# A change to a kernel

A Trainium2 kernel in raw Bass. Each change is traced through the code before it is run; then its result is given, and at the end why.

## The inputs

From the reference program:

~~~python
kernel_name = 'mk_metaformer_d1_conv_nhwc128_r4_95fa12'
_drawn_inputs = setup_inputs
def setup_inputs(seed: int=0):
    np.random.seed(seed)
    _w = jnp.asarray
    def _rec_inputs():
        import jax
        import jax.numpy as jnp
        _gk = jax.random.key(seed)
        x = -0.000125 + 0.9999 * jax.random.normal(jax.random.fold_in(_gk, 1), (16, 32, 32, 32), jnp.float32)
        return x
    x = _rec_inputs()
    def _L0_conv_setup():
        import jax, jax.numpy as jnp
        import numpy as np
        N, C, H, W = (16, 32, 32, 32)
        key = jax.random.key(seed)
        ks = jax.random.split(key, 11)
        u = lambda k, shape: jax.random.uniform(k, shape, jnp.float32, 0.1, 0.9)
        return {'x': jax.random.normal(ks[0], (N, C, H, W), jnp.float32), 'Wq': jax.random.normal(ks[1], (C, C), jnp.float32) / np.float32(np.sqrt(C)), 'Wk': jax.random.normal(ks[2], (C, C), jnp.float32) / np.float32(np.sqrt(C)), 'Wv': jax.random.normal(ks[3], (C, C), jnp.float32) / np.float32(np.sqrt(C)), 'rq': u(ks[4], (C, H, H)), 'rk': u(ks[5], (C, H, H)), 'rv': u(ks[6], (C, H, H)), 'Gq': u(ks[7], (1,)), 'Gk': u(ks[8], (1,)), 'Gv1': u(ks[9], (1,)), 'Gv2': u(ks[10], (1,))}
    _L0_conv_all = _L0_conv_setup()
    _L0_conv_in = {k: v for k, v in _L0_conv_all.items() if k in ('Wq', 'Wk', 'Wv', 'rq', 'rk', 'rv', 'Gq', 'Gk', 'Gv1', 'Gv2')}
    del _L0_conv_all
    def _L0_ffn_setup():
        import jax, jax.numpy as jnp
        import numpy as np
        BN_EPS = 1e-05
        key = jax.random.key(seed)
        k1, k2, k3 = jax.random.split(key, 3)
        B, T, I, H = (16, 512, 32, 32)
        x = jax.random.normal(k1, (B, T, I), dtype=jnp.float32)
        W = jax.random.normal(k2, (H, I), dtype=jnp.float32) * (1.0 / np.sqrt(I))
        V = jnp.linalg.qr(jax.random.normal(k3, (H, H), dtype=jnp.float32))[0]
        gamma = jnp.ones((H,), dtype=jnp.float32)
        beta = jnp.zeros((H,), dtype=jnp.float32)
        return {'x': x, 'W': W, 'V': V, 'gamma': gamma, 'beta': beta}
    _L0_ffn_all = _L0_ffn_setup()
    _L0_ffn_in = {k: v for k, v in _L0_ffn_all.items() if k in ('W', 'V', 'gamma', 'beta')}
    del _L0_ffn_all
    return {'x': x, 'L0_conv_Wq': _L0_conv_in['Wq'], 'L0_conv_Wk': _L0_conv_in['Wk'], 'L0_conv_Wv': _L0_conv_in['Wv'], 'L0_conv_rq': _L0_conv_in['rq'], 'L0_conv_rk': _L0_conv_in['rk'], 'L0_conv_rv': _L0_conv_in['rv'], 'L0_conv_Gq': _L0_conv_in['Gq'], 'L0_conv_Gk': _L0_conv_in['Gk'], 'L0_conv_Gv1': _L0_conv_in['Gv1'], 'L0_conv_Gv2': _L0_conv_in['Gv2'], 'L0_ffn_W': _L0_ffn_in['W'], 'L0_ffn_V': _L0_ffn_in['V'], 'L0_ffn_gamma': _L0_ffn_in['gamma'], 'L0_ffn_beta': _L0_ffn_in['beta']}
def setup_inputs(seed=0):
    import zlib
    import numpy as np
    out = dict(_drawn_inputs(seed))
    spreads = {'L0_ffn_gamma': (1.0, 0.6), 'L0_ffn_beta': (0.0, 0.456)}
    factors = {'L0_conv_rq': 3.801, 'L0_conv_rk': 6.431}
    for name, (base, spread) in spreads.items():
        noise = np.random.default_rng([zlib.crc32(name.encode()), seed]).standard_normal(out[name].shape)
        drawn = base * np.exp(spread * noise) if base else spread * noise
        out[name] = jnp.asarray(drawn.astype(out[name].dtype))
    for name, factor in factors.items():
        out[name] = (out[name] * factor).astype(out[name].dtype)
    return out
~~~

## The kernel

This version passes the check below. Parts that the changes do not touch are left out, as marked.

~~~python
from contextlib import ExitStack
import concourse.bass as bass
from concourse import mybir
P = 128
G = 4
Q = 4
C = 32
COLS = Q * C * C
IMG = C * C
BANK = 512
ROWS = 4
STREAMS = 4
SEG = C // STREAMS
GROUPS = SEG // ROWS
UNITS = 2 * Q
HALF = C // 2
PIECES4 = C // ROWS
CHUNKS = 4
RUN = 2
# ... lines 20 to 22 left out
LN_PARTS = [(0, 0, 16), (0, 16, 16), (1, 0, 32), (2, 0, 32), (3, 0, 32)]
ON_DVE = [(0, 3), (1, 1), (1, 3), (2, 1), (2, 3)]
PIECES = [(0, 4), (4, 2), (6, 2)]
# ... lines 26 to 36 left out
def metaformer_kernel(nc, x, Wq, Wk, Wv, rq, rk, rv, Gq, Gk, Gv1, Gv2, W, V, gamma, beta, out):
    d = float(C) ** 0.5
    x_dram = x.rearrange("(q g) c i j -> q (g c) (i j)", g=G)
    out_dram = out.rearrange("(q g) c i j -> (g c) q (i j)", g=G)
    with ExitStack() as ctx:
        def sb(name, shape, dt=F32):
            return ctx.enter_context(nc.sbuf_tensor(name, shape, dt))
        def sem(name):
            return ctx.enter_context(nc.semaphore(name))
        spread4 = sb("spread4", [P, Q, G, IMG])
        xin = sb("xin", [P, Q, C, C])
        y_tile = sb("y_tile", [P, COLS])
        u_tile = sb("u_tile", [P, COLS])
        v_tile = sb("v_tile", [P, COLS])
# ... lines 51 to 58 stand in the diff
        x2 = u_tile[:, :].rearrange("p (q i j) -> p q i j", q=Q, i=C)
        x2n = y_tile[:, :].rearrange("p (q i j) -> p q i j", q=Q, i=C)
        result = x2n
        v_t = v_tile[:, :].rearrange("p (j g c) -> p j g c", j=C, g=G)
        states = v_tile[:, :].rearrange("p (i q c) -> p i q c", i=C, q=Q)
        rel = rel_tile[:, :].rearrange("p (b g i j) -> p b g i j", b=2, g=G, i=HALF)
# ... lines 65 to 71 stand in the diff
        r_in = att_tile[0:2 * C, 0:IMG]
        rv_in = att_tile[:, IMG:2 * IMG]
        rv_s = att_tile[:, 2 * IMG:3 * IMG].rearrange("p (i h) -> p i h", i=C)
        back = xin[:, :, :, :].rearrange("p q i j -> p (q i j)")
        square = sb("square", [P, 2, IMG])
        stat = sb("stat", [P, 4, Q, C])
        soft = sb("soft", [P, 2, CHUNKS, C])
        stat2 = sb("stat2", [P, 4, UNITS, HALF])
        warm = sb("warm", [P, 2, STREAMS, Q, C + 1])
        wsmall = sb("wsmall", [P, 5, C])
        wturned = sb("wturned", [P, 3, C])
        m_fac = sb("m_fac", [P, C])
        w_bd = sb("w_bd", [P, 3, P])
        r_fac = sb("r_fac", [P, C, C])
        rv_t = sb("rv_t", [P, C, C])
# ... lines 87 to 92 left out
        blank = sb("blank", [P, BANK], BF16)
        bn = sb("bn", [P, UNITS, 6])
# ... lines 95 to 100 left out
        bn_eps = sb("bn_eps", [P, 1])
        table_load = sb("table_load", [P, 1])
        diff = square[:, :, :].rearrange("p b (k m) -> p (b k) m", k=2)
        agreed = sb("agreed", [P, 1])
        diffsum = sb("diffsum", [P, 1])
        repeat_flag = sb("repeat_flag", [1, 1], I32)
        ps = ctx.enter_context(nc.psum_tensor("ps", [P, 8, BANK], F32))
        names = """x_in0 x_in1 x_in2 x_in3 x_in4 wqk_in w_in r_in_s rv_in gates_in gates2_in affine_in zeros average_set
        spread_zero0 spread_zero1 spread_zero2 spread_zero3 y_in0 y_in1 y_in2 y_in3 att_in0 att_in1
        nought_set eps1_set eps2_set bn_eps_set ones_set blank_set turned wv_set w_spread
        m_product m_set w_set r_product r_ready rv_scaled rv_set
# ... lines 112 to 118 stand in the diff
        diff_d diff_sum agreed agree_count flag
        f_marked f_start f_seeded f_preact f_state f_turned""".split()
        S = {n: sem(n) for n in names}
        block = ctx.enter_context(nc.Block())
        def bank(k):
            return ps[:, k, :]
        def group(g):
            return slice(C * g, C * (g + 1))
        SCORE_A, SCORE_B = 2, 0
        SIDE = [6, 7]
        R_BANK = 0
        EARLY_BANKS = [0, 1, 6, 7]
        EARLY = len(EARLY_BANKS)
        WSUM_BANK = [0, 4]
        WX_BANK = [2, 3]
        def wait_y(eng, q):
            if q in (1, 2):
                eng.wait_ge(S["y_ready_pool"], q)
# ... lines 137 to 152 stand in the diff
            return t[:, HALF * (k // Q):HALF * (k // Q + 1), k % Q, :]
        def side_bank(n):
            return bank(SIDE[n % 2])
        def ln_scale(eng, n, done):
            q, row, k = LN_PARTS[n]
            eng.tensor_tensor(y[:, q, row:row + k, :], centred[:, q, row:row + k, :],
                              stat[:, 3, q, row:row + k].unsqueeze(2).broadcast_to([P, k, C]),
                              ALU.mult).then_inc(S[done], 1)
        def round_row(t):
            return (t - WARM) % SEG
# ... lines 163 to 185 left out
        for t in range(1, ROUNDS):
            if t == 1 or round_row(t) % ROWS == 0:
# ... lines 188 to 190 left out
        def rec_bank(t, r):
            return 2 * r + round_row(t) // ROWS
        def rec_slot(t, r):
            k = round_row(t) % ROWS
            return ps[:, rec_bank(t, r), P * k:P * (k + 1)]
        def seed_place(n, r):
            t, k = SEEDS[n]
            row, at = SEG * r + round_row(t), round_row(t) % ROWS
            return (bank(rec_bank(t, r))[:, P * at:P * (at + k)],
                    wx[:, row:row + k, :].rearrange("p i m -> p (i m)"))
# ... lines 201 to 203 left out
        def wait_seeded(eng, n, r):
            if (n, r) in ACT_SEEDED:
                eng.wait_ge(S["seeded_act"], ACT_SEEDED.index((n, r)) + 1)
            else:
                eng.wait_ge(S["seeded"], DVE_SEEDED.index((n, r)) + 1)
# ... lines 209 to 211 left out
        def wait_added(eng, n, r):
            for own in (True, False):
                before = [k for k, a in enumerate([a for a in ADDS if added_on_dve(*a) == own]) if a[1] == r and a[0] <= n]
                if before:
                    eng.wait_ge(S["added_dve"] if own else S["added_pool"], before[-1] + 1)
        @block.sync
        def _(sp):
            def load_x(n):
                q, row, k = LN_PARTS[n]
                sp.dma_start(xin[:, q, row:row + k, :].rearrange("p i j -> p (i j)"),
                             x_dram[q][:, C * row:C * (row + k)]).then_inc(S[f"x_in{n}"], 16)
            def load_small(k, w, done):
                sp.dma_start(wsmall[:, k, :], bass.AP(w.tensor, 0, [[0, G], [C, C], [1, C]])).then_inc(S[done], 16)
# ... lines 225 to 240 stand in the diff
            load_small(4, Wq, "wqk_in")
            load_x(2)
            load_x(3)
            load_x(4)
            for k, a in enumerate((rq, rk)):
                sp.dma_start(r_in[group(k), :], a.rearrange("c h i -> c (h i)")).then_inc(S["r_in_s"], 16)
            load_gate(0, Gq, "gates_in")
            load_gate(1, Gk, "gates_in")
            load_small(0, Wv, "w_in")
            load_small(1, W, "w_in")
# ... lines 251 to 253 left out
            for k, a in enumerate((gamma, beta)):
                sp.dma_start(affine[:, k:k + 1], bass.AP(a.tensor, 0, [[0, G], [1, C], [1, 1]])).then_inc(S["affine_in"], 16)
# ... lines 256 to 259 left out
            for g in range(G):
                sp.dma_start(rv_in[group(g), :], rv.rearrange("c h i -> c (h i)")).then_inc(S["rv_in"], 16)
            for n in range(CHUNKS):
                spread_att(n)
            for n, row, k in STORES:
                for r in order(WARM):
                    wait_added(sp, n, r)
                    rows = slice(SEG * r + row, SEG * r + row + k)
                    sp.dma_start(out_dram[:, :, C * rows.start:C * rows.stop],
                                 result[:, :, rows, :].rearrange("p q i j -> p q (i j)")).then_inc(S["stored"], 16)
            sp.wait_ge(S["flag"], 1)
            repeat = sp.value_load(repeat_flag[0:1, 0:1], min_val=0, max_val=1)
            with sp.If(repeat == 1):
                sp.wait_ge(S["f_turned"], 2 * STREAMS * GROUPS)
                sp.dma_start(out_dram, result[:, :, :, :].rearrange("p q i j -> p q (i j)")).then_inc(S["stored"], 16)
                sp.wait_ge(S["stored"], STORED + 16)
            sp.wait_ge(S["stored"], STORED)
        def turn_back(row, k, r):
            rows = slice(SEG * r + row, SEG * r + row + k)
            at = P * (SEG * r + row)
            return nc.vector.transpose(back[:, at:at + P * k].rearrange("p (q i j) -> p i q j", q=Q, i=k),
                                       states[:, rows, :, :])
        def add_back(eng, row, k, r):
            rows = slice(SEG * r + row, SEG * r + row + k)
            at = P * (SEG * r + row)
            return eng.tensor_tensor(result[:, :, rows, :], back[:, at:at + P * k].rearrange("p (q i j) -> p q i j", q=Q, i=k),
                                     x2[:, :, rows, :], ALU.add)
        @block.gpsimd
        def _(pool):
            nc.gpsimd.memset(nought[:, :], 0.0).then_inc(S["nought_set"], 1)
            nc.gpsimd.memset(ln1_eps[:, :], LN1_EPS).then_inc(S["eps1_set"], 1)
            nc.gpsimd.memset(spread4[:, 0, 2:4, :], 0.0).then_inc(S["spread_zero0"], 1)
            nc.gpsimd.memset(spread4[:, 2, :, :], 0.0).then_inc(S["spread_zero2"], 1)
            nc.gpsimd.memset(spread4[:, 3, 0:2, :], 0.0).then_inc(S["spread_zero3"], 1)
            def ln_centre(n):
                q = LN_PARTS[n][0]
                pool.wait_ge(S["ln_sum"], n + 1)
                nc.gpsimd.tensor_scalar(stat[:, 1, q, :], stat[:, 0, q, :], 1.0 / C, None, ALU.mult).then_inc(S["ln_mean"], 1)
                pool.wait_ge(S["ln_mean"], q)
                nc.gpsimd.tensor_tensor(centred[:, q, :, :], xin[:, q, :, :], stat[:, 1, q, :].unsqueeze(2).broadcast_to([P, C, C]),
                                        ALU.subtract).then_inc(S["ln_centred"], 1)
            ln_centre(2)
            nc.gpsimd.memset(spread4[:, 3, 2:4, :], 0.0).then_inc(S["spread_zero3"], 1)
# ... lines 303 to 312 left out
            for g in range(G):
                nc.gpsimd.tensor_copy(w_bd[group(g), :, group(g)], wturned[group(g), :, :]).then_inc(S["w_set"], 1)
# ... lines 315 to 321 left out
            pool.wait_ge(S["zeros"], 2)
            for k in range(1 - G, G):
                nc.gpsimd.affine_select(out=average[:, :, :], in_=average[:, :, :], compare_op=ALU.not_equal,
                                        fill=1.0 / G, base=C * k, pattern=[[-C, G], [-1, C]],
                                        channel_multiplier=1).then_inc(S["average_set"], 1)
                pool.wait_ge(S["average_set"], k + G)
            def shift_scores(n):
                pool.wait_ge(S["score_max"], n + 1)
                nc.gpsimd.tensor_tensor(att_m[:, n, :, :], att_m[:, n, :, :],
                                        soft[:, 0, n, :].unsqueeze(2).broadcast_to([P, C, C]),
# ... lines 332 to 343 stand in the diff
            def centre(k):
                pool.wait_ge(S["t_sum"], k + 1)
                nc.gpsimd.tensor_scalar(stat2[:, 1, k, :], stat2[:, 0, k, :], 1.0 / C, None, ALU.mult).then_inc(S["t_mean"], 1)
                pool.wait_ge(S["t_mean"], k + 1)
                nc.gpsimd.tensor_tensor(unit(x2n, k), unit(x2, k), stat2[:, 1, k, :].unsqueeze(2).broadcast_to([P, HALF, C]),
                                        ALU.subtract).then_inc(S["t_centred"], 1)
            def scale(k):
                pool.wait_ge(S["t_rstd"], k + 1)
                pool.wait_ge(S["t_squared"], k + 1)
                nc.gpsimd.tensor_tensor(unit(x2n, k), unit(x2n, k), stat2[:, 3, k, :].unsqueeze(2).broadcast_to([P, HALF, C]),
# ... lines 354 to 371 stand in the diff
                    add_back(nc.gpsimd, *PIECES[n], r).then_inc(S["added_pool"], 1)
        @block.scalar
        def _(act):
            act.wait_ge(S["nought_set"], 1)
            nc.scalar.copy(spread4[:, 1, :, :], nought[:, 0:1].unsqueeze(2).broadcast_to([P, G, IMG])
                           ).then_inc(S["spread_zero1"], 1)
            nc.scalar.preload_act_table(ACT.Sqrt)
            def ln_square(n):
                q, row, k = LN_PARTS[n]
                if n < 2:
# ... lines 382 to 388 left out
                nc.scalar.activation(square[:, n % 2, 0:C * k], centred[:, q, row:row + k, :].rearrange("p i j -> p (i j)"),
                                     ACT.Square).then_inc(S["ln_squared"], 1)
            def ln_std(n):
                q, row, k = LN_PARTS[n]
                act.wait_ge(S["ln_sum2"], n + 1)
                act.wait_ge(S["eps1_set"], 1)
                nc.scalar.activation(stat[:, 3, q, row:row + k], stat[:, 2, q, row:row + k], ACT.Sqrt,
                                     bias=ln1_eps[:, :], scale=1.0 / C).then_inc(S["ln_std"], 1)
            def spread_out(k, at):
                act.wait_ge(S["gates_in"], 32)
                act.wait_ge(S["wqk_in"], 32)
                nc.scalar.activation(spread[group(k), :].rearrange("p (g c) -> p g c", g=G),
                                     wsmall[group(k), at, :].unsqueeze(1).broadcast_to([C, G, C]), ACT.Identity,
                                     scale=gates[group(k), k:k + 1]).then_inc(S["w_spread"], 1)
            def u_half(q, k):
                act.wait_ge(S["u_product"], 2 * q + k + 1)
                nc.scalar.copy(u_tile[:, IMG * q + BANK * k:IMG * q + BANK * (k + 1)], bank(SIDE[k])).then_inc(S["u_half"], 1)
            def rel_out(n):
                rows = slice(ROWS * (n % 4), ROWS * (n % 4 + 1))
                act.wait_ge(S["rel_product"], n + 1)
                nc.scalar.copy(rel[:, n // 4, :, rows, :], side_bank(n).rearrange("p (i g j) -> p g i j", i=ROWS, g=G)
                               ).then_inc(S["rel_ready"], 1)
            def score_exp(n):
                act.wait_ge(S["score_shifted"], n + 1)
                nc.scalar.activation(att_tile[:, IMG * n:IMG * (n + 1)], att_tile[:, IMG * n:IMG * (n + 1)], ACT.Exp
                                     ).then_inc(S["score_exp"], 1)
            def value_out(n):
                act.wait_ge(S["value_product"], n - EARLY + 1)
                nc.scalar.copy(v_tile[:, BANK * n:BANK * (n + 1)], bank(n)).then_inc(S["value_ready"], 1)
            def turn_y(q):
                wait_y(act, q)
                if q == 2:
# ... lines 421 to 427 stand in the diff
            ln_square(1)
            ln_std(0)
            ln_std(1)
            ln_square(2)
            turn_y(0)
            ln_std(2)
            u_half(0, 0)
            u_half(0, 1)
            spread_out(0, 4)
            spread_out(1, 3)
# ... lines 438 to 448 left out
            nc.scalar.mul(r_fac[:, :, :], ps[:, R_BANK:R_BANK + 2, :].rearrange("p b (h i) -> p i (b h)", i=C), 1.0 / d
# ... lines 450 to 460 left out
            nc.scalar.activation(first_beta, ps[:, 3, 0:1], ACT.Identity, bias=affine[:, 1:2], scale=0.5).then_inc(S["first_beta"], 1)
            act.wait_ge(S["rv_in"], 16 * G)
            nc.scalar.mul(rv_s, rv_in.rearrange("p (h i) -> p i h", h=C), gates[:, 3:4]).then_inc(S["rv_scaled"], 1)
            nc.scalar.preload_act_table(ACT.Exp)
            for n in range(PIECES4):
                rel_out(n)
            score_exp(0)
            score_exp(1)
            value_out(4)
            value_out(5)
            value_out(6)
            value_out(7)
            score_exp(2)
# ... lines 474 to 483 stand in the diff
                                     unit(x2n, k), ACT.Square).then_inc(S["t_squared"], 1)
            def t_std(k):
                act.wait_ge(S["t_sum2"], k + 1)
                act.wait_ge(S["eps2_set"], 1)
                nc.scalar.activation(stat2[:, 3, k, :], stat2[:, 2, k, :], ACT.Sqrt,
                                     bias=ln2_eps[:, :], scale=1.0 / C).then_inc(S["t_std"], 1)
            def wx_out(k):
# ... lines 491 to 515 stand in the diff
            wx_out(7)
            act.wait_ge(S["bn_var"], 1)
            act.wait_ge(S["bn_eps_set"], 1)
            nc.scalar.activation(std, ps[:, 7, 1:2], ACT.Sqrt, bias=bn_eps[:, :]).then_inc(S["bn_std"], 1)
            nc.scalar.activation(table_load[:, :], bn_eps[:, :], ACT.Sigmoid)
            act.wait_ge(S["bn_shift"], 1)
            def act_seeds(n):
                for m, r in ACT_SEEDED:
                    if m == n:
                        if rec_bank(SEEDS[n][0], r) == WARM_BANK:
                            act.wait_ge(S["warmed"], 1)
                        out, rows = seed_place(n, r)
                        nc.scalar.activation(out, rows, ACT.Identity, bias=shift, scale=scl
# ... lines 529 to 531 left out
            for t in range(ROUNDS):
                for r in order(t):
                    if t == 0:
                        nc.scalar.activation(state_out(t, r), wx_q[:, SEG * r + round_row(t), :, :],
                                             ACT.Sigmoid, bias=first_shift, scale=scl).then_inc(S["state"], 1)
# ... lines 537 to 553 left out
        def _(dve):
            nc.vector.memset(spread4[:, 0, 0:2, :], 0.0).then_inc(S["spread_zero0"], 1)
            def ln_sum(n):
                q, row, k = LN_PARTS[n]
                rows = slice(row, row + k)
                dve.wait_ge(S[f"x_in{n}"], 16)
                nc.vector.tensor_reduce(stat[:, 0, q, rows], xin[:, q, rows, :], AX_X, ALU.add).then_inc(S["ln_sum"], 1)
            def ln_centre(n):
                q, row, k = LN_PARTS[n]
                rows = slice(row, row + k)
                dve.wait_ge(S["ln_sum"], n + 1)
                nc.vector.scalar_tensor_tensor(out=centred[:, q, rows, :],
                                               in0=stat[:, 0, q, rows].unsqueeze(2).broadcast_to([P, k, C]), scalar=-1.0 / C,
                                               in1=xin[:, q, rows, :], op0=ALU.mult, op1=ALU.add).then_inc(S["ln_centred_dve"], 1)
            def ln_sum2(n):
                q, row, k = LN_PARTS[n]
                dve.wait_ge(S["ln_squared"], n + 1)
                nc.vector.tensor_reduce(stat[:, 2, q, row:row + k],
                                        square[:, n % 2, 0:C * k].rearrange("p (i j) -> p i j", j=C),
                                        AX_X, ALU.add).then_inc(S["ln_sum2"], 1)
            def ln_rstd(n):
                q, row, k = LN_PARTS[n]
                dve.wait_ge(S["ln_std"], n + 1)
                nc.vector.reciprocal(stat[:, 3, q, row:row + k], stat[:, 3, q, row:row + k]).then_inc(S["ln_rstd"], 1)
# ... lines 578 to 603 left out
            def early_out(n):
                dve.wait_ge(S["early_product"], n + 1)
                nc.vector.tensor_copy(v_tile[:, BANK * n:BANK * (n + 1)], bank(EARLY_BANKS[n])).then_inc(S["early_ready"], 1)
# ... lines 607 to 609 left out
            nc.vector.transpose(rv_t[:, :, :], rv_s).then_inc(S["rv_set"], 1)
            def score_add(n):
                first = SCORE_A if n < 2 else SCORE_B
                if n < 2:
                    dve.wait_ge(S["score_a"], 1)
                else:
                    dve.wait_ge(S["score_b_low"], 1)
                    dve.wait_ge(S["score_b_high"], 1)
                dve.wait_ge(S["rel_ready"], PIECES4 // 2 * (n // 2 + 1))
                gs = slice(2 * (n % 2), 2 * (n % 2) + 2)
                nc.vector.tensor_tensor(att[:, n, :, :, :],
                                        ps[:, first:first + 4, :].rearrange("p b (j g i) -> p g i (b j)", g=G, i=HALF)[:, gs],
                                        rel_x[:, n, :, :, :], ALU.add).then_inc(S["score_sum"], 1)
            def score_max(n):
                dve.wait_ge(S["score_sum"], n + 1)
                nc.vector.tensor_reduce(soft[:, 0, n, :], att_m[:, n, :, :], AX_X, ALU.max).then_inc(S["score_max"], 1)
            def weight_sum(n):
                dve.wait_ge(S["score_exp"], n + 1)
                nc.vector.tensor_reduce(soft[:, 1, n, :], att_m[:, n, :, :], AX_X, ALU.add).then_inc(S["weight_sum"], 1)
                dve.wait_ge(S["weight_sum"], n + 1)
                nc.vector.reciprocal(soft[:, 1, n, :], soft[:, 1, n, :]).then_inc(S["weight_recip"], 1)
            def relv_out(n):
                rows = slice(ROWS * n, ROWS * (n + 1))
                dve.wait_ge(S["relv_product"], n + 1)
                nc.vector.tensor_tensor(x2[:, :, rows, :], bank(4 + n % 4).rearrange("p (i q j) -> p q i j", i=ROWS, q=Q),
# ... lines 635 to 648 stand in the diff
            score_max(3)
            weight_sum(2)
            weight_sum(3)
            weigh(3)
            for n in range(PIECES4 // 2):
                relv_out(n)
            def residual(k):
                half, q = k // Q, k % Q
                dve.wait_ge(S["relv_ready"], 4 * (half + 1))
                dve.wait_ge(S["wsum_product"], half + 1)
                first = WSUM_BANK[half]
# ... lines 660 to 672 stand in the diff
                                        AX_X, ALU.add).then_inc(S["t_sum2"], 1)
# ... lines 674 to 735 stand in the diff
            gmean, gvar, off, spr, negmean = (bnv[:, k:k + 1] for k in range(5))
            dve.wait_ge(S["bn_part"], UNITS)
            nc.vector.bn_aggr(bnv[:, 0:2], bn[:, :, :]).then_inc(S["bn_group"], 1)
            dve.wait_ge(S["bn_mean"], 1)
            nc.vector.tensor_tensor(off, gmean, ps[:, 7, 0:1], ALU.subtract).then_inc(S["bn_off"], 1)
            nc.vector.tensor_scalar(negmean, ps[:, 7, 0:1], -1.0, None, ALU.mult).then_inc(S["bn_mean_s"], 1)
            dve.wait_ge(S["bn_off"], 1)
            nc.vector.scalar_tensor_tensor(out=spr, in0=off, scalar=off, in1=gvar, op0=ALU.mult,
                                           op1=ALU.add).then_inc(S["bn_spread"], 1)
            dve.wait_ge(S["bn_std"], 1)
# ... lines 746 to 748 left out
            nc.vector.tensor_tensor(scl, std, affine[:, 0:1], ALU.mult).then_inc(S["bn_scale"], 1)
# ... lines 750 to 752 left out
            nc.vector.scalar_tensor_tensor(out=first_shift, in0=scl, scalar=negmean, in1=first_beta, op0=ALU.mult,
                                           op1=ALU.add).then_inc(S["first_shift"], 1)
            nc.vector.scalar_tensor_tensor(out=shift, in0=scl, scalar=negmean, in1=affine[:, 1:2], op0=ALU.mult,
                                           op1=ALU.add).then_inc(S["bn_shift"], 1)
            dve.wait_ge(S["bn_shift"], 1)
            def seed(n, r):
                out, rows = seed_place(n, r)
                return nc.vector.tensor_scalar(out, rows, scl, shift, ALU.mult, ALU.add)
# ... lines 761 to 767 left out
            def finish(n):
                row, k = PIECES[n]
                for r in order(WARM):
                    dve.wait_ge(S["state"], count(WARM + row + k - 1, r))
                    turn_back(row, k, r).then_inc(S["turned_back"], 1)
                for r in order(WARM):
                    if added_on_dve(n, r):
                        dve.wait_ge(S["turned_back"], ADDS.index((n, r)) + 1)
                        add_back(nc.vector, row, k, r).then_inc(S["added_dve"], 1)
# ... lines 777 to 785 left out
            nc.vector.tensor_tensor_reduce(diff[:, 1, :], diff[:, 0, :], diff[:, 0, :], 1.0, 0.0,
                                           ALU.mult, ALU.add, diffsum[:, :]).then_inc(S["diff_sum"], 1)
# ... lines 788 to 794 left out
            with dve.If(repeat == 1):
# ... lines 796 to 804 left out
                for h in range(GROUPS):
                    for r in range(STREAMS):
                        n = GROUPS * (STREAMS * h + r)
                        turn_back(ROWS * h, ROWS, r).then_inc(S["f_turned"], 1)
                        dve.wait_ge(S["f_turned"], n + 1)
                        add_back(nc.vector, ROWS * h, ROWS, r).then_inc(S["f_turned"], 1)
                        dve.wait_ge(S["f_turned"], n + 2)
        @block.tensor
        def _(pe):
            pe.wait_ge(S["wqk_in"], 32)
            for g in range(G):
                ins = nc.tensor.matmul(ps[group(g), 1, 0:C], wsmall[group(g), 3, :], wsmall[group(g), 4, :],
                                       start=True, stop=True)
            ins.then_inc(S["m_product"], 1)
            def keep_warm(k, n):
                for _ in range(n):
                    ins = nc.tensor.matmul(bank(k), xin[:, 0, 0:4, :].rearrange("p i j -> p (i j)"),
# ... lines 822 to 824 left out
            def relative_factor():
                pe.wait_ge(S["w_spread"], 2)
                pe.wait_ge(S["r_in_s"], 16 * 2)
                for k in range(2):
                    ins = nc.tensor.matmul(bank(R_BANK + k), spread[:, :], r_in[:, BANK * k:BANK * (k + 1)],
                                           start=True, stop=True)
                ins.then_inc(S["r_product"], 1)
            def project_u(q):
                wait_y(pe, q)
                for k in range(2):
                    if q >= 1:
                        pe.wait_ge(S["u_half"], 2 * (q - 1) + k + 1)
                    for g in range(G):
                        p = group(g)
                        ins = nc.tensor.matmul(bank(SIDE[k])[p, :], m_fac[p, :],
                                               y_tile[p, IMG * q + BANK * k:IMG * q + BANK * (k + 1)],
                                               start=True, stop=True)
                    ins.then_inc(S["u_product"], 1)
            def score(half, j, q):
# ... lines 844 to 850 stand in the diff
                    for q in range(Q):
                        ins = score(half, j, q)
                return ins
            def relative_scores(n):
                if n >= 2:
                    pe.wait_ge(S["rel_ready"], n - 1)
# ... lines 857 to 863 stand in the diff
                for k in range(ROWS):
                    j = ROWS * n + k
                    for q in range(Q):
                        ins = nc.tensor.matmul(bank(at)[group(q), P * k:P * (k + 1)], y[:, q, :, j],
                                               w_bd[:, 0, :], start=True, stop=True)
                ins.then_inc(S[done], 1)
            def relative_values(n):
                half, row = n // 4, ROWS * (n % 4)
                if n < 4:
                    pe.wait_ge(S["value_ready"], n + 1)
                else:
                    pe.wait_ge(S["relv_ready"], n - 3)
# ... lines 876 to 882 stand in the diff
                first = WSUM_BANK[half]
                for j in range(C):
                    if half and j % 8 == 0:
                        pe.wait_ge(S["relv_ready"], 5 + j // 8)
# ... lines 887 to 893 stand in the diff
                pe.wait_ge(S["t_turned"], k + 1)
                if k < 2:
                    pe.wait_ge(S["x2_ready"], Q)
                else:
                    pe.wait_ge(S["wx_ready"], k - 1)
                nc.tensor.matmul(bank(WX_BANK[k % 2]), w_bd[:, 1, :], by_row(tokens, k),
                                 start=True, stop=True).then_inc(S["wx_product"], 1)
            pe.wait_ge(S["x_in0"], 16)
            keep_warm(2, 4)
            pe.wait_ge(S["m_set"], 1)
# ... lines 904 to 922 left out
            scores(0, range(C)).then_inc(S["score_a"], 1)
            pe.wait_ge(S["early_ready"], EARLY)
            for n in range(PIECES4):
                relative_scores(n)
            scores(1, range(HALF)).then_inc(S["score_b_low"], 1)
            pe.wait_ge(S["score_sum"], 2)
            scores(1, range(HALF, C)).then_inc(S["score_b_high"], 1)
            pe.wait_ge(S["rel_ready"], PIECES4)
            for n in range(EARLY, PIECES4):
# ... lines 932 to 934 left out
            for n in range(PIECES4 // 2):
                relative_values(n)
            pe.wait_ge(S["score_sum"], CHUNKS)
            weighted_sums(0)
            pe.wait_ge(S["att_in1"], 16 * Q * 2)
            for n in range(PIECES4 // 2, PIECES4):
                relative_values(n)
            weighted_sums(1)
            def blank_banks(ks):
                for k in ks:
                    ins = nc.tensor.matmul(bank(k), blank[:, 0:P], blank[:, :], start=True, stop=True)
                return ins
            pe.wait_ge(S["blank_set"], 1)
            pe.wait_ge(S["x2_ready"], Q)
# ... lines 949 to 952 left out
            pe.wait_ge(S["x2_ready"], UNITS)
# ... lines 954 to 980 left out
            with pe.If(repeat == 1):
                nc.tensor.matmul(bank(0), w_bd[:, 2, :], wx[:, 0:ROWS, :].rearrange("p i m -> p (i m)"),
                                 start=True, stop=True).then_inc(S["f_marked"], 1)
                with pe.Fori(0, SEGMENTS - 1) as n:
                    pe.wait_ge(S["f_start"], n + 1)
                    for s in range(SEG):
                        for r in range(STREAMS):
                            if s % ROWS == 0:
                                pe.wait_ge(S["f_seeded"], n * (GROUPS * STREAMS) + (STREAMS * (s // ROWS) + r + 1))
# ... lines 990 to 1015 left out
~~~

## The check

Each version is built for the chip and then run in the instruction-level simulator with its race detector on. The run must end, and the outputs must be finite and agree with the reference within bounds. A version can fail by a data race, a semaphore race, a deadlock, NaN or inf, wrong values, a read of memory that it has not written, or a refusal by the build. The simulator fills memory that was never written with NaN and refuses most reads of bytes that still belong to an earlier tile.

## Change 1, to the kernel above

~~~diff
--- before.py
+++ after.py
@@ -51,8 +51,8 @@
         rel_tile = sb("rel_tile", [P, COLS])
         att_tile = sb("att_tile", [P, COLS])
         y = y_tile[:, :].rearrange("p (q i j) -> p q i j", q=Q, i=C)
-        y_bd = spread4[:, :, :, :].rearrange("p q g (jp i t) -> p q g jp i t", i=C, t=RUN)
-        att_bd = spread4[:, :, :, :].rearrange("p x q (jp g i t) -> p x q jp g i t", g=2, i=HALF, t=RUN)
+        y_bd = spread4[:, :, :, :].rearrange("p q g (b jp i t) -> p q g b jp i t", b=2, i=HALF, t=RUN)
+        att_bd = spread4[:, :, :, :].rearrange("p g q (b jp i t) -> p g q b jp i t", b=2, i=HALF, t=RUN)
         centred = rel_tile[:, :].rearrange("p (q i j) -> p q i j", q=Q, i=C)
         u = u_tile[:, :].rearrange("p (q h j) -> p q h j", q=Q, h=C)
         turned_y = [att_tile[:, 3 * IMG:4 * IMG], u_tile[:, 3 * IMG:4 * IMG], att_tile[:, 0:IMG], att_tile[:, 3 * IMG:4 * IMG]]
@@ -65,7 +65,7 @@
         rel_x = rel_tile[:, :].rearrange("p (x g i j) -> p x g i j", x=CHUNKS, g=2, i=HALF)
         tokens = rel_tile[:, :].rearrange("p (i q c) -> p i q c", i=C, q=Q)
         att = att_tile[:, :].rearrange("p (x g i j) -> p x g i j", x=CHUNKS, g=2, i=HALF)
-        turned_att = rel_tile[:, :].rearrange("p (x jp m t) -> p x m jp t", x=CHUNKS, m=C, t=RUN)
+        turned_att = rel_tile[:, :].rearrange("p (x g jp i t) -> p x g i jp t", x=CHUNKS, g=2, i=HALF, t=RUN)
         att_m = att_tile[:, :].rearrange("p (x m j) -> p x m j", x=CHUNKS, j=C)
         wx = att_tile[:, :].rearrange("p (i m) -> p i m", i=C)
         wx_q = att_tile[:, :].rearrange("p (i q c) -> p i q c", i=C, q=Q)
@@ -112,7 +112,7 @@
         ln_sum ln_mean ln_centred_dve ln_centred ln_squared ln_sum2 ln_std ln_rstd y_ready_dve y_ready_pool y_turned_act
         u_product u_half rel_product rel_ready score_a score_b_low score_b_high score_sum score_max score_shifted
         score_exp weight_sum weight_recip weights weights_dve wsum_product early_product early_ready value_product value_ready
-        relv_product relv_ready t_centred_dve x2_ready t_sum t_mean t_centred t_squared t_sum2 t_std t_rstd t_norm t_norm_dve
+        relv_product relv_ready x2_ready t_sum t_mean t_centred t_squared t_sum2 t_std t_rstd t_norm
         t_turned wx_product wx_ready bn_part bn_group  bn_mean bn_mean_s bn_off bn_spread
         bn_var bn_std bn_rstd bn_scale bn_shift half_product first_beta first_shift seeded_act
         warm_zero warmed seeded preact state turned_back added_dve added_pool stored
@@ -137,16 +137,13 @@
             else:
                 eng.wait_ge(S["y_ready_dve"], {0: 2, 3: 3}[q])
         def in_pairs(t):
-            return t.rearrange("p (jp i t) -> p i jp t", i=C, t=RUN)
+            return t.rearrange("p (b jp i t) -> p b i jp t", b=2, i=HALF, t=RUN)
         def by_pairs(t):
             return t.rearrange("p i (jp t) -> p i jp t", t=RUN)
         def recip_of(n):
-            return soft[:, 1, n, :].unsqueeze(2).unsqueeze(3).broadcast_to([P, C, C // RUN, RUN])
+            return soft[:, 1, n // 2, HALF * (n % 2):HALF * (n % 2 + 1)].unsqueeze(2).unsqueeze(3).broadcast_to([P, HALF, C // RUN, RUN])
         def wait_weights(eng, n):
-            if n < CHUNKS - 1:
-                eng.wait_ge(S["weights"], n + 1)
-            else:
-                eng.wait_ge(S["weights_dve"], 1)
+            eng.wait_ge(S["weights_dve" if n % 2 else "weights"], 2 * (n // 2 + 1))
         def unit(t, k):
             return t[:, k % Q, HALF * (k // Q):HALF * (k // Q + 1), :]
         def by_row(t, k):
@@ -225,16 +222,19 @@
             def load_gate(k, gate, done):
                 sp.dma_start(gates[:, k:k + 1], bass.AP(gate.tensor, 0, [[0, P], [1, 1]])).then_inc(S[done], 16)
             def spread_y(q):
-                sp.wait_ge(S["y_turned_act"], q + 1)
+                sp.wait_ge(S["y_turned_act"], 2 * (q + 1))
                 sp.wait_ge(S[f"spread_zero{q}"], 2 if q in (0, 3) else 1)
                 for g in range(G):
                     sp.dma_start(spread4[group(g), q, g, :], turned_y[q][group(g), :]).then_inc(S[f"y_in{q}"], 16)
             def spread_att(n):
                 wait_weights(sp, n)
-                sp.wait_ge(S["score_b_high"], 1)
+                half, gs = n // 2, slice(2 * (n % 2), 2 * (n % 2) + 2)
+                sp.wait_ge(S["score_b_high" if half else "score_a"], 1)
+                sp.wait_ge(S["rel_product"], PIECES4 // 2 * (half + 1))
                 for q in range(Q):
-                    sp.dma_start(spread4[group(q), n, q, :], rel_tile[group(q), IMG * n:IMG * (n + 1)]
-                                 ).then_inc(S[f"att_in{n // 2}"], 16)
+                    sp.dma_start(spread4[group(q), gs, q, BANK * half:BANK * (half + 1)],
+                                 rel_tile[group(q), IMG * n:IMG * (n + 1)].rearrange("p (g k) -> p g k", g=2)
+                                 ).then_inc(S[f"att_in{half}"], 16)
             load_x(0)
             load_x(1)
             load_small(3, Wk, "wqk_in")
@@ -332,12 +332,12 @@
                                         ALU.subtract).then_inc(S["score_shifted"], 1)
             def weigh(n):
                 pool.wait_ge(S["weight_recip"], n + 1)
-                nc.gpsimd.tensor_tensor(turned_att[:, n, :, :, :], by_pairs(att_m[:, n, :, :]), recip_of(n), ALU.mult
-                                        ).then_inc(S["weights"], 1)
+                for g in range(2):
+                    nc.gpsimd.tensor_tensor(turned_att[:, n, g, :, :, :], by_pairs(att[:, n, g, :, :]), recip_of(2 * n + g), ALU.mult
+                                            ).then_inc(S["weights"], 1)
             shift_scores(0)
             shift_scores(1)
             weigh(0)
-            weigh(1)
             shift_scores(2)
             shift_scores(3)
             weigh(2)
@@ -354,18 +354,20 @@
                                         ALU.mult).then_inc(S["t_norm"], 1)
             centre(0)
             centre(1)
+            scale(0)
             centre(2)
             centre(3)
-            scale(0)
             scale(1)
+            centre(4)
             scale(2)
-            scale(3)
-            centre(4)
             centre(5)
             centre(6)
+            scale(3)
+            centre(7)
             scale(4)
             scale(5)
             scale(6)
+            scale(7)
             for n, r in ADDS:
                 if not added_on_dve(n, r):
                     pool.wait_ge(S["turned_back"], ADDS.index((n, r)) + 1)
@@ -421,7 +423,8 @@
                     act.wait_ge(S["r_product"], 1)
                 if q == 3:
                     act.wait_ge(S["y_in0"], 16 * G)
-                nc.scalar.copy(in_pairs(turned_y[q]), by_pairs(y[:, q, :, :])).then_inc(S["y_turned_act"], 1)
+                for b in range(2):
+                    nc.scalar.copy(in_pairs(turned_y[q])[:, b], by_pairs(y[:, q, HALF * b:HALF * (b + 1), :])).then_inc(S["y_turned_act"], 1)
             ln_square(0)
             act.wait_ge(S["m_product"], 1)
             nc.scalar.mul(m_fac[:, :], ps[:, 1, 0:C], 1.0 / d).then_inc(S["m_set"], 1)
@@ -474,10 +477,7 @@
             score_exp(3)
             nc.scalar.preload_act_table(ACT.Sqrt)
             def t_square(k):
-                if k < UNITS - 1:
-                    act.wait_ge(S["t_centred"], k + 1)
-                else:
-                    act.wait_ge(S["t_centred_dve"], 1)
+                act.wait_ge(S["t_centred"], k + 1)
                 if k >= 2:
                     act.wait_ge(S["t_sum2"], k - 1)
                 nc.scalar.activation(square[:, k % 2, 0:BANK].rearrange("p (i j) -> p i j", j=C),
@@ -491,25 +491,25 @@
                 act.wait_ge(S["wx_product"], k + 1)
                 nc.scalar.copy(by_row(wx_q, k), bank(WX_BANK[k % 2]).rearrange("p (i c) -> p i c", c=C)).then_inc(S["wx_ready"], 1)
             t_square(0)
+            t_std(0)
             t_square(1)
-            t_std(0)
+            t_std(1)
             t_square(2)
-            t_std(1)
+            t_std(2)
+            wx_out(0)
             t_square(3)
-            t_std(2)
             t_std(3)
             t_square(4)
-            wx_out(0)
+            t_std(4)
             t_square(5)
-            wx_out(1)
             t_square(6)
-            wx_out(2)
+            t_std(5)
             t_square(7)
-            t_std(4)
-            t_std(5)
-            wx_out(3)
             t_std(6)
             t_std(7)
+            wx_out(1)
+            wx_out(2)
+            wx_out(3)
             wx_out(4)
             wx_out(5)
             wx_out(6)
@@ -635,14 +635,16 @@
                                         xin[:, :, rows, :], ALU.add).then_inc(S["relv_ready"], 1)
             def weigh(n):
                 dve.wait_ge(S["weight_recip"], n + 1)
-                nc.vector.tensor_tensor(turned_att[:, n, :, :, :], by_pairs(att_m[:, n, :, :]), recip_of(n), ALU.mult
-                                        ).then_inc(S["weights_dve"], 1)
+                for g in range(2):
+                    nc.vector.tensor_tensor(turned_att[:, n, g, :, :, :], by_pairs(att[:, n, g, :, :]), recip_of(2 * n + g), ALU.mult
+                                            ).then_inc(S["weights_dve"], 1)
             score_add(0)
             score_max(0)
             score_add(1)
             score_max(1)
             weight_sum(0)
             weight_sum(1)
+            weigh(1)
             score_add(2)
             score_max(2)
             score_add(3)
@@ -660,13 +662,9 @@
                 nc.vector.tensor_tensor(unit(x2, k),
                                         ps[:, first:first + 4, :].rearrange("p b (j q i) -> p q i (b j)", q=Q, i=HALF)[:, q],
                                         unit(x2, k), ALU.add).then_inc(S["x2_ready"], 1)
+            def t_sum(k):
                 dve.wait_ge(S["x2_ready"], k + 1)
                 nc.vector.tensor_reduce(stat2[:, 0, k, :], unit(x2, k), AX_X, ALU.add).then_inc(S["t_sum"], 1)
-                if k == UNITS - 1:
-                    dve.wait_ge(S["t_sum"], k + 1)
-                    nc.vector.scalar_tensor_tensor(out=unit(x2n, k), in0=stat2[:, 0, k, :].unsqueeze(2).broadcast_to([P, HALF, C]),
-                                                   scalar=-1.0 / C, in1=unit(x2, k), op0=ALU.mult, op1=ALU.add
-                                                   ).then_inc(S["t_centred_dve"], 1)
             def t_sum2(k):
                 dve.wait_ge(S["t_squared"], k + 1)
                 nc.vector.tensor_reduce(stat2[:, 2, k, :], square[:, k % 2, 0:BANK].rearrange("p (m j) -> p m j", j=C),
@@ -674,62 +672,65 @@
             def t_rstd(k):
                 dve.wait_ge(S["t_std"], k + 1)
                 nc.vector.reciprocal(stat2[:, 3, k, :], stat2[:, 3, k, :]).then_inc(S["t_rstd"], 1)
-                if k == UNITS - 1:
-                    dve.wait_ge(S["t_rstd"], k + 1)
-                    dve.wait_ge(S["t_squared"], k + 1)
-                    nc.vector.tensor_tensor(unit(x2n, k), unit(x2n, k),
-                                            stat2[:, 3, k, :].unsqueeze(2).broadcast_to([P, HALF, C]),
-                                            ALU.mult).then_inc(S["t_norm_dve"], 1)
             def t_turn(k):
-                if k < UNITS - 1:
-                    dve.wait_ge(S["t_norm"], k + 1)
-                else:
-                    dve.wait_ge(S["t_norm_dve"], 1)
+                dve.wait_ge(S["t_norm"], k + 1)
                 nc.vector.transpose(by_row(tokens, k), unit(x2n, k)).then_inc(S["t_turned"], 1)
             def bn_part(k):
-                dve.wait_ge(S["wx_ready"], k + 1)
-                nc.vector.bn_stats(bn[:, k, :], by_row(wx_q, k)).then_inc(S["bn_part"], 1)
+                if k < UNITS - 2:
+                    dve.wait_ge(S["wx_ready"], k + 1)
+                    nc.vector.bn_stats(bn[:, k, :], by_row(wx_q, k)).then_inc(S["bn_part"], 1)
+                else:
+                    dve.wait_ge(S["wx_product"], k + 1)
+                    nc.vector.bn_stats(bn[:, k, :], bank(WX_BANK[k % 2])).then_inc(S["bn_part"], 1)
             residual(0)
+            t_sum(0)
             relv_out(4)
+            residual(1)
             relv_out(5)
-            residual(1)
+            t_sum(1)
+            t_sum2(0)
+            residual(2)
+            t_rstd(0)
+            t_sum(2)
+            t_sum2(1)
+            t_turn(0)
+            residual(3)
             relv_out(6)
+            t_sum2(2)
             relv_out(7)
-            residual(2)
-            residual(3)
-            t_sum2(0)
-            t_sum2(1)
-            t_rstd(0)
-            t_sum2(2)
+            t_sum(3)
+            residual(4)
             t_rstd(1)
+            t_sum(4)
+            t_rstd(2)
+            residual(5)
             t_sum2(3)
-            t_rstd(2)
+            t_sum(5)
+            residual(6)
+            t_sum2(4)
+            t_sum(6)
             t_rstd(3)
-            residual(4)
-            t_turn(0)
-            residual(5)
-            t_turn(1)
-            residual(6)
-            t_turn(2)
             residual(7)
-            t_turn(3)
-            t_sum2(4)
             t_sum2(5)
-            t_rstd(4)
+            t_sum(7)
             bn_part(0)
             t_sum2(6)
+            t_rstd(4)
+            t_turn(1)
+            t_sum2(7)
+            t_turn(2)
             t_rstd(5)
+            t_turn(3)
             bn_part(1)
-            t_sum2(7)
+            t_turn(4)
+            bn_part(2)
             t_rstd(6)
-            t_turn(4)
+            t_turn(5)
             t_rstd(7)
-            bn_part(2)
-            t_turn(5)
+            bn_part(3)
             t_turn(6)
+            bn_part(4)
             t_turn(7)
-            bn_part(3)
-            bn_part(4)
             bn_part(5)
             bn_part(6)
             bn_part(7)
@@ -844,7 +845,7 @@
                 first = SCORE_B if half else SCORE_A
                 at = G * HALF * (j % 8)
                 return nc.tensor.matmul(ps[group(q), first + j // 8, at:at + G * HALF].rearrange("p (g i) -> p g i", g=G),
-                                        u[:, q, :, j], y_bd[:, q, :, j // RUN, HALF * half:HALF * (half + 1), j % RUN],
+                                        u[:, q, :, j], y_bd[:, q, :, half, j // RUN, :, j % RUN],
                                         start=True, stop=True)
             def scores(half, js):
                 for j in js:
@@ -857,7 +858,7 @@
                 for k in range(ROWS):
                     for q in range(Q):
                         ins = nc.tensor.matmul(side_bank(n)[group(q), P * k:P * (k + 1)].rearrange("p (g jp t) -> p g jp t", g=G, t=RUN),
-                                               r_fac[:, ROWS * n + k, :], y_bd[:, q, :, :, ROWS * n + k, :],
+                                               r_fac[:, ROWS * n + k, :], y_bd[:, q, :, n // 4, :, ROWS * (n % 4) + k, :],
                                                start=True, stop=True)
                 ins.then_inc(S["rel_product"], 1)
             def project_values(n, at, done):
@@ -876,7 +877,7 @@
                 for k in range(ROWS):
                     for g in range(G):
                         ins = nc.tensor.matmul(bank(4 + n % 4)[group(g), P * k:P * (k + 1)].rearrange("p (q jp t) -> p q jp t", q=Q, t=RUN),
-                                               rv_t[:, ROWS * n + k, :], att_bd[:, 2 * half + g // 2, :, :, g % 2, row + k, :],
+                                               rv_t[:, ROWS * n + k, :], att_bd[:, g, :, half, :, row + k, :],
                                                start=True, stop=True)
                 ins.then_inc(S["relv_product"], 1)
             def weighted_sums(half):
@@ -887,7 +888,7 @@
                     at = Q * HALF * (j % 8)
                     for g in range(G):
                         ins = nc.tensor.matmul(ps[group(g), first + j // 8, at:at + Q * HALF].rearrange("p (q i) -> p q i", q=Q),
-                                               v_t[:, j, g, :], att_bd[:, 2 * half + g // 2, :, j // RUN, g % 2, :, j % RUN],
+                                               v_t[:, j, g, :], att_bd[:, g, :, half, j // RUN, :, j % RUN],
                                                start=True, stop=True)
                 ins.then_inc(S["wsum_product"], 1)
             def project_wx(k):
~~~

### Trace

1. Hunks in order.
- `y_bd` and `att_bd` views of `spread4`: the 1024 columns of a block become (b 2, jp 16, i 16, t 2).
- `turned_att` view of `rel_tile`: (x 4, g 2, jp 16, i 16, t 2).
- Names: `t_centred_dve` and `t_norm_dve` removed.
- `in_pairs`, `recip_of` (half a chunk), `wait_weights` (counts of 2 on two semaphores).
- SP: `spread_y` waits 2(q+1) on `y_turned_act`; `spread_att` writes two blocks of 512 columns, with waits on `score_a` or `score_b_high`, and on `rel_product`.
- Pool: `weigh` twice per chunk, `weigh(1)` gone; new centre/scale order, with unit 7 added.
- ACT: two copies per `turn_y`; simpler `t_square` wait; new order.
- DVE: `weigh` in two, `weigh(1)` added; `t_sum` split from `residual`; unit 7 centre and scale removed; `bn_part(6)` and `(7)` read PSUM banks 2 and 3; new order.
- PE: operand indices for `y_bd` and `att_bd`.

2. Shapes of the y path. For b=0, `in_pairs(turned_y[q])[:, 0]` is [P,16,16,2] and `by_pairs(y[:, q, 0:16, :])` is [P,16,16,2]; b=1 writes columns 512..1023. Two increments per q give 2, 4, 6, 8, matching `2 * (q + 1)`. The waits for q=2 and q=3 stand before the loop and cover both copies. Score operand `y_bd[:, q, :, half, j // RUN, :, j % RUN]` is [P,4,16] against an output of (g 4, i 16). The relative operand for n=5, k=2 is half 1, local row 6, absolute row 22 = 4*5+2. It agrees.

3. Shapes of the attention path. `att[:, n, g]` viewed in pairs is [P,16,16,2]; `recip_of(2n+g)` selects `soft[:, 1, n, 16g:16g+16]`, where m = 16g+i as in `att_m`. `turned_att[:, n, g]` has the same shape and fills 512 contiguous columns in (jp i t) order. `spread_att(3)` has half 1, gs 2..3 and sends each 512-column run to columns 512..1023 of blocks g=2,3 at position q, partitions of group q. `att_bd[:, g, :, half, ...]` reads just those. Off-diagonal blocks keep the zeros, since both uses write only [group(a), X, a]. Values are preserved, and element operations keep three free dimensions.

4. Counts. Pool `weigh(0)` and `weigh(2)` bring `weights` to 2 and 4; DVE `weigh(1)` and `weigh(3)` bring `weights_dve` to 2 and 4. `wait_weights` asks 2, 2, 4, 4. The attention DMAs stay 4 per chunk, so each `att_in` reaches 128 = `16 * Q * 2`, as the printed `att_in1` wait needs.

5. Can the earlier `spread_att(0)` overwrite y still in use? It writes columns 0..511 of blocks 0 and 1. Readers of half 0 are `scores(0, ...)`, closed by `score_a`, and `relative_scores(0..3)`, closed by `rel_product` >= 4. `scores(1, ...)` and `relative_scores(4..7)` read columns 512..1023, byte-disjoint. Half 1 waits `score_b_high` and 8. The Trainium skill states that matmuls complete in program order, so an increment on the last one covers the earlier ones. Project steps read `y_tile`, not `spread4`.

6. Does DVE `weigh(1)` overwrite `rel` too soon? It writes chunk 1 of `rel_tile`, read by `score_add(1)`; the chain `score_sum`, `score_max`, Exp, `weight_sum`, `weight_recip` >= 2 separates them. `rel_out(4..7)` writes chunks 2 and 3. It closes.

7. `tokens` also lies in `rel_tile`. `t_turn(0)` now runs before `residual(4)`, writing inside chunks 0 and 1. The DMAs reading these must have landed before PE uses them; `residual(0)` follows `wsum_product`, whose operand comes from them. The exact `att_in0` wait is in lines 932 to 934, left out, but unchanged. Units 4..7 follow `att_in1` >= 128. `wx_out(0)` writes `att_tile` chunks 0 and 1, whose readers `weigh(0)` and `weigh(1)` precede those DMAs.

8. Deadlock walk. DVE: `t_sum(0)`, pool `centre(0)`, ACT `t_square(0)`, DVE `t_sum2(0)`, ACT `t_std(0)`, DVE `t_rstd(0)`, pool `scale(0)`, `t_turn(0)`. Before `t_sum2(2)`, `t_sum(2)` has run and pool reaches `centre(2)` after `scale(0)`.
Middle: `t_sum2(3)` needs `t_square(3)`, which on ACT follows `wx_out(0)`; that needs `project_wx(0)`, itself needing `t_turned` 1 and `x2_ready` 4, both available.
For pool, `centre(4)` follows `scale(1)` needing `t_rstd` 2, present before `t_sum2(4)`. `centre(5)` follows `scale(2)`, with `t_rstd(2)` present. `centre(7)` follows `scale(3)`, and `t_rstd(3)` precedes `residual(7)`. `t_square(7)` then serves `t_sum2(7)`.
Last: `t_rstd(7)`, `scale(7)`, `t_turn(7)`; of the turns, `bn_part(4)` needs none later than `t_turn(4)`.
`weighted_sums(1)` needs `relv_ready` up to 8, and `relv_out(7)` precedes `residual(4)`.

9. One open edge: is `project_wx(0)` on PE ahead of `pe.wait_ge(S["x2_ready"], UNITS)`? At `t_sum2(3)` only six residuals have run, so a later place would hang. Lines 949 to 952 between the waits for `Q` and `UNITS` are left out. The inner wait `x2_ready` >= `Q` for k<2 fits an early place without proving it.

10. `square` slots: `t_square(k)` waits `t_sum2` >= k-1, so slot k%2 has been reduced. `scale(k)` waits `t_squared` k+1 before rewriting `x2n`. Unit 7 now uses `t_centred` 8 and `t_norm` 8, produced by `centre(7)` and `scale(7)`. No printed line uses the removed names.

11. `bn_part(6)` reads bank 2 after `wx_product` 7, and `wx_out(6)` on ACT reads bank 2 after the same count, unordered. Both only read. The Trainium skill says on its PSUM page that ScalarE and VectorE reading one bank and quadrant at once also collide on silicon. The bytes do not conflict for a detector that asks for a write; whether the check counts two reads is not shown. [P,512] fp32 fills one bank, and VectorE may read PSUM. No later project step reuses banks 2 or 3, since 6 and 7 are last. The DVE seeds follow DVE's own wait for `bn_part` 8; ACT seeds wait `bn_shift`, which descends from `bn_part` 8. PE writes in hidden lines remain unseen.

12. Weighing: the layout, counts and printed order close. The riskiest new access to `spread4` is closed by `score_a` with `rel_product` >= 4. Residual risks are the read-read bank overlap in step 11, certain to be unordered but between readers, and the unseen PE place in step 9. A pass is the likelier forecast.

Verdict before the run: it passes the check (chance of passing: 66 in 100).

### Result

The version failed with a data race.

~~~text
PsumBankConflict: PSUM bank conflict (core 0): Activation READ(ps) and the earlier DVE READ(ps) both use PSUM bank 2, partitions 0-31, and nothing orders them: the earlier instruction is DVE instruction #103 and engine Activation is only synchronized with DVE instructions through #99.
Prior Instruction I-998 : DVE BNStats wait:S[wx_product]>=7 out=[dt.float32@bn_set+36:[[48, 128], [1, 6]]] in=[dt.float32@ps_set+1024:[[4096, 128], [1, 512]]]  update:S[bn_part]++1
Current Instruction I-486 : ACT TensorCopy wait:S[wx_product]>=7 out=[dt.float32@att_tile_set+2112:[[4096, 128], [128, 16], [1, 32]]] in=[dt.float32@ps_set+1024:[[4096, 128], [1, 512]]]  update:S[wx_ready]++1
~~~

## Trying a fix

Step 11 found this unordered pair. `bn_part(6)` is DVE #103 and `wx_out(6)` the ACT copy, both on bank 2 after `wx_product` 7; `bn_part(7)` and `wx_out(7)` repeat it on bank 3. Gating the copies on `bn_part` orders both pairs and keeps the direct PSUM statistics.

~~~diff
--- before.py
+++ after.py
@@ -490,4 +490,6 @@
             def wx_out(k):
                 act.wait_ge(S["wx_product"], k + 1)
+                if k >= UNITS - 2:
+                    act.wait_ge(S["bn_part"], k + 1)
                 nc.scalar.copy(by_row(wx_q, k), bank(WX_BANK[k % 2]).rearrange("p (i c) -> p i c", c=C)).then_inc(S["wx_ready"], 1)
             t_square(0)
~~~

Counts 7 and 8 of `bn_part` come from the two statistics reads, so each copy follows its reader. They need only `wx_ready` up to 6, so no cycle forms; DVE seeds follow `bn_std`, issued behind `wx_out(7)`. `wx_ready` 8 now covers both readers, but `bn_group` does not cover the last copies. A left-out PE write to bank 2 or 3 after `bn_group` could still conflict, which seems less likely than a pass. Chance of passing: 82 in 100.

The patched version passed the check.

The run confirms that no reported conflict is left on banks 2 and 3 with both copies gated; it was not run on a chip. The patch cures the fault: the two `wx_out` copies follow their statistics reads, and the direct PSUM reads stay. It gives up the overlap of each copy with its read. The forecast's left-out PE write was a guess, and the run reported none. Making `bn_part` wait for `wx_ready` would also order the pair.

## Why change 1 failed

The deciding rule is on the Trainium skill's PSUM page: two engines in one bank and quadrant at once collide, reads against reads included.

Before the change, `bn_part` waited for `wx_ready` at k+1 and read `wx_q` in SBUF, so DVE's statistics touched neither bank.

On a chip, the page reports status 1004 and mostly wrong data for colliding readers, so a run could be harmed where the two reads overlap.

The trace in hindsight. Step 11 had the pair and the skill's statement that two readers collide. It then discounted the finding with "The bytes do not conflict for a detector that asks for a write", an assumption with no support, and step 12 weighed the overlap as a residual risk.

The rule asks for no write, and the check fails a version for a data race. With equal waits on both engines, a failure was the better forecast.

Step 9's doubt was not what the run reported, and the patched version, which passed, keeps that order unchanged. Step 11 said too that ACT seeds wait for `bn_shift`, descending from `bn_part` 8; that holds, but it orders later writes and not these two reads.

To carry over. When a change makes a second engine read or write a PSUM bank directly, check that a semaphore wait, or a chain of them, orders it against every other engine's access to that bank and quadrant, reads included; two engines waiting on the same producer count are not ordered with each other by that wait.
